# A change to a kernel

A Trainium2 kernel in raw Bass. Each change is traced through the code before it is run; then its result is given, and at the end why.

## The inputs

From the reference program:

~~~python
kernel_name = 'mk_perceiver_d2_seqx_r8_2aa58b'
~~~

The reference program's inputs, by name, type and shape:

~~~text
x: float32 [8, 32, 512]
ctx_4096: float32 [8, 512, 512]
mask_1x1xSxS2_ff0: float32 [1, 1, 32, 512]
L0_xattn_Wq: float32 [512, 4096]
L0_xattn_Wk: float32 [512, 1024]
L0_xattn_Wv: float32 [512, 1024]
L0_xattn_Wo: float32 [4096, 512]
L0_xattn_q_norm_w: float32 [128]
L0_xattn_k_norm_w: float32 [128]
L0_attn_up_w: float32 [128, 512]
L0_attn_gate_w: float32 [128, 512]
L0_attn_local_point: float32 [128]
L0_attn_local_approx_output: float32 [512, 128]
L0_attn_fuse_weight: float32 [512, 128, 6]
L0_attn_discount_factor: float32 [6]
L0_attn_ffn_gate_w: float32 [1248, 512]
L0_attn_ffn_up_w: float32 [1248, 512]
L0_attn_ffn_down_w: float32 [512, 1248]
L0_ffn_w1q: float32 [1376, 128]
L0_ffn_a1: float32 [2, 512]
L0_ffn_b1: float32 [1376, 2]
L0_ffn_w3q: float32 [1376, 128]
L0_ffn_a3: float32 [2, 512]
L0_ffn_b3: float32 [1376, 2]
L0_ffn_w2q: float32 [512, 344]
L0_ffn_a2: float32 [2, 1376]
L0_ffn_b2: float32 [512, 2]
L1_xattn_Wq: float32 [4096, 512]
L1_xattn_Wk: float32 [1024, 512]
L1_xattn_Wv: float32 [1024, 512]
L1_xattn_Wo: float32 [512, 4096]
L1_xattn_q_norm_w: float32 [128]
L1_xattn_k_norm_w: float32 [128]
L1_attn_Wq: float32 [512, 512]
L1_attn_Wk: float32 [128, 512]
L1_attn_Wv: float32 [128, 512]
L1_attn_Wo: float32 [512, 512]
L1_ffn_gate_w: float32 [16, 512]
L1_ffn_w_gate_up: float32 [16, 256, 512]
L1_ffn_w_down: float32 [16, 512, 128]
L1_ffn_shared_w_gate_up: float32 [1024, 512]
L1_ffn_shared_w_down: float32 [512, 512]
~~~

## The kernel

This version passes the check below. Parts that the changes do not touch are left out, as marked.

~~~python
from contextlib import ExitStack
import numpy as np
import concourse.bass as bass
from concourse import mybir
ALU = mybir.AluOpType
ACT = mybir.ActivationFunctionType
AX = mybir.AxisListType
F32 = mybir.dt.float32
F32R = mybir.dt.float32r
P = 128
B, SEQ, D = 8, 32, 512
TOK = B * SEQ
TT = TOK // P
BT = P // SEQ
DC = D // P
CTX = 512
# ... lines 17 to 19 left out
UNIT_H = 4
UNITS = B * KVH // UNIT_H
UW = UNIT_H * HD
# ... lines 23 to 28 left out
def need(eng, sem, value):
    if isinstance(value, int) and value <= 0:
        return
    eng.wait_ge(sem, value)
# ... lines 33 to 36 left out
def as_f32(ap):
    return ap.bitcast(F32)
class Space:
# ... lines 40 to 50 left out
    def twins(self, name, shape):
        if self.region is not None:
            return self.region.twins(name, shape)
        at = self.nc.sbuf_base
        raw = self.sb(name, shape)
# ... lines 56 to 60 left out
        sem = self.nc.alloc_semaphore(f"{self.tag}_{name}")
# ... lines 62 to 73 left out
        self.stage = stage
# ... lines 75 to 115 left out
class KeyValueWeights:
    HALVES = 2
# ... lines 118 to 120 left out
        self.raw, lo = s.twins("wkv_lo", [P, 4, DC * UW])
# ... lines 122 to 126 left out
    def part(self, ap, n):
        at, width = n % self.HALVES, DC * UW // self.HALVES
        return ap[:, self.order[n // self.HALVES], at * width:(at + 1) * width]
    def load(self, sp, i):
        sp.dma_start(self.raw[:, self.order[i], :], self.src[self.order[i]]).then_inc(self.loaded[i], 16)
# ... lines 132 to 135 left out
    def make_lo(self, dve, n):
        dve.wait_ge(self.hi_ready, n + 1)
        self.nc.vector.tensor_tensor(self.part(self.split[1], n), self.part(self.raw, n),
                                     as_f32(self.part(self.split[0], n)), ALU.subtract).then_inc(self.lo_ready, 1)
# ... lines 140 to 148 left out
def is_at(i, value):
    return isinstance(i, int) and i == value
# ... lines 151 to 182 left out
class Context:
# ... lines 184 to 186 left out
        self.raw, lo = s.twins("cT_lo", [P, CT, DC * P])
# ... lines 188 to 200 left out
    def make_lo(self, dve, b, k):
        dve.wait_ge(self.hi_ready, CT * b + k + 1)
        self.nc.vector.tensor_tensor(self.split[1][:, k, :], self.raw[:, k, :],
                                     as_f32(self.split[0][:, k, :]), ALU.subtract).then_inc(self.lo_ready, 1)
    def wait_tile(self, pe, b, k):
        pe.wait_ge(self.lo_ready, CT * b + k + 1)
class OutputWeights:
# ... lines 208 to 218 left out
    def raw(self, n):
# ... lines 220 to 222 left out
    def load(self, sp, n):
        sp.dma_start(self.raw(n), self.src[n]).then_inc(self.loaded[n % self.RING], 16)
# ... lines 225 to 229 left out
    def make_lo(self, dve, i):
        hi, lo = self.tile(i // 2)
        dve.wait_ge(self.hi_ready, i + 1)
        self.nc.vector.tensor_tensor(self.half(lo, i), self.half(self.raw(i // 2), i), as_f32(self.half(hi, i)),
                                     ALU.subtract).then_inc(self.lo_ready, 1)
    def wait_tile(self, pe, n):
        pe.wait_ge(self.lo_ready, 2 * n + 2)
class OutputProjection:
    PARTS = [(n, t) for n in range(4) for t in range(TT)] + [(n, t) for t in range(TT) for n in range(4, 8)]
    RING = 4
    def __init__(self, nc, s, x, oT, wo, context, ybank, ot_ready, v_proj):
        self.nc, self.x, self.oT, self.wo, self.ybank = nc, x, oT, wo, ybank
# ... lines 242 to 245 left out
        self.added = s.sem("y_added")
# ... lines 247 to 260 left out
    def make_lo(self, dve, q):
        dve.wait_ge(self.o_hi, q + 1)
        self.nc.vector.tensor_tensor(self.place(self.split[1], q), self.heads(q),
                                     as_f32(self.place(self.split[0], q)), ALU.subtract).then_inc(self.o_lo, 1)
# ... lines 265 to 274 left out
    def add(self, dve, t):
        dve.wait_ge(self.used, len(self.PARTS) - (TT - 1 - t) * 4)
        self.nc.vector.tensor_tensor(self.x[:, t, :], self.x[:, t, :], self.ybank[t],
                                     ALU.add).then_inc(self.added, 1)
def queries(layer, ctx, banks, ahead=None):
# ... lines 280 to 328 left out
    def place(act, n):
        if n < 0:
            return
        bank = tbank[n % 2][:, :]
# ... lines 333 to 347 left out
    def sync(sp):
# ... lines 349 to 369 left out
        if vl is not None:
            sp.wait_ge(vl_ready, 2 * TT)
            sp.wait_ge(vl_rest, 2 * TT)
            for part in range(2):
                sp.dma_start(g["vlat_dram"][part].rearrange("(t p) n -> p t n", p=P),
                             as_f32(vl[:, part, :, :])).then_inc(vl_stored, 16)
    def gpsimd(pool):
# ... lines 377 to 385 left out
        for n in range(NN):
# ... lines 387 to 393 left out
            nc.gpsimd.tensor_tensor(ms[:, k, :], ss[:, k, :], const[:, 1, :], ALU.add).then_inc(meaned, 1)
# ... lines 395 to 397 left out
    def tensor(pe):
# ... lines 399 to 406 left out
        def project(t, wt, bank, before=None):
# ... lines 408 to 414 left out
        for n in range(N0):
            tile, t = divmod(n, TT)
            def before(c):
# ... lines 418 to 426 left out
            project(t, stream.tile(tile), pbank[n % SLOTS], before).then_inc(projected, 1)
# ... lines 428 to 444 left out
    def scalar(act):
        def first_tile(half):
            stream.make_hi(act, 0, half, projected, TT)
        if ahead:
            lora.scalar(act, mix, first_tile)
        for t in range(TT):
            if first:
                for c in (2 * t, 2 * t + 1):
                    stream.make_first_hi(act, c)
            ln.make_hi(act, t)
        def square(n):
            k = n % SLOTS
            act.wait_ge(projected, n + 1)
            need(act, summed, n - 1)
            nc.scalar.activation(sq[:, k % 2, :], pbank[k][:], ACT.Square, scale=HD ** -0.5).then_inc(squared, 1)
        act.wait_ge(norm_ready, 2)
        for n in range(N0):
            tile, t = divmod(n, TT)
            if t == 0 and tile + 1 < NQ:
                for half in range(2):
                    stream.make_hi(act, tile + 1, half, projected, TT)
            square(n)
            place(act, n - LAG)
            if kv_half(n) is not None:
                kvw.make_hi(act, kv_half(n))
            if tile == NQ - 1 and not NL:
                for k in (2 * t, 2 * t + 1):
                    context.make_hi(act, 0, k)
        for j in range(NL):
            square(N0 + j)
            place(act, N0 + j - LAG)
            kvw.make_hi(act, 2 * kvw.HALVES + j)
        if NL:
            for j in range(2 * TT):
                half, t = divmod(j, TT)
                context.make_hi(act, 0, j)
                act.wait_ge(vl_proj, j + 1)
                if j == 0:
                    act.wait_ge(stream.lo_ready, 2 * (NQ - stream.skip))
                nc.scalar.activation(vl[:, 0, t, half * UW:(half + 1) * UW], pbank[j][:],
                                     ACT.Copy).then_inc(vl_ready, 1)
                if j < LAG:
                    place(act, NN - LAG + j)
        else:
            place(act, NN - LAG)
    def vector(dve):
        def head_norm():
            dve.wait_ge(small_loaded, 16)
            nc.vector.tensor_tensor(nk[:, 2:3], nk[:, 0:1], nk[:, 1:2], ALU.mult).then_inc(norm_ready, 1)
            dve.wait_ge(norm_ready, 1)
            nc.vector.tensor_scalar(nk[:, 3:4], nk[:, 2:3], HD ** -0.5, None,
                                    ALU.mult).then_inc(norm_ready, 1)
        def first_tile(half):
            stream.make_lo(dve, 0, half)
        if ahead:
            lora.vector(dve, mix, head_norm, first_tile)
            lora.add(dve, 0)
            dve.wait_ge(lora.added, 1)
# ... lines 503 to 505 left out
            dve.wait_ge(lora.added, 2)
# ... lines 507 to 526 left out
        def sums(n):
# ... lines 528 to 530 left out
            nc.vector.tensor_reduce(ss[:, k, :], heads(sq[:, k % 2, :]), AX.X,
                                    ALU.add).then_inc(summed, 1)
        def normalise(n):
# ... lines 534 to 538 left out
            nc.vector.tensor_tensor(heads(xn[:, k, :]), heads(pbank[k][:, :]),
                                    rstd[:, k, :].unsqueeze(2).broadcast_to([P, UNIT_H, HD]),
                                    ALU.mult).then_inc(normed, 1)
# ... lines 542 to 558 left out
        if NL:
            for j in range(2 * TT):
# ... lines 561 to 563 left out
                nc.vector.tensor_tensor(vl[:, 1, t, half * UW:(half + 1) * UW], pbank[j][:],
                                        as_f32(vl[:, 0, t, half * UW:(half + 1) * UW]),
                                        ALU.subtract).then_inc(vl_rest, 1)
# ... lines 567 to 579 left out
SD = D // SH
SKW = SKV * SD
SHALF = P // SEQ
# ... lines 583 to 585 left out
class Region:
    def __init__(self, nc, tag, start, end):
        self.nc, self.tag, self.at, self.end = nc, tag, -(-start // 64) * 64, end
# ... lines 589 to 599 left out
    def twins(self, name, shape):
        at = self.at
        return self.sb(name, shape), self.nc.alloc_sbuf_tensor_at(f"{self.tag}_{name}_r", shape, F32R, offset=at)
    def split(self, name, shape):
        at = self.at
        raw = self.sb(name + "_raw", shape)
        return raw, (self.sb(name + "_hi", shape, F32R),
                     self.nc.alloc_sbuf_tensor_at(f"{self.tag}_{name}_lo", shape, F32R, offset=at))
class LayerNormSteps:
# ... lines 609 to 628 left out
    def root(self, pool, t):
        pool.wait_ge(self.eps_added, 1)
        pool.wait_ge(self.mv_done, t + 1)
        self.nc.gpsimd.tensor_scalar(self.rstd[:, t, 0:1], self.mv[:, t, 1:2], EPS_LN, None,
                                     ALU.add).then_inc(self.eps_added, 1)
# ... lines 634 to 636 left out
    def normalise(self, dve, t):
        dve.wait_ge(self.rstd_done, t + 1)
        self.nc.vector.tensor_scalar(self.xn[:, t, :], self.x[:, t, :], self.mv[:, t, 0:1],
                                     self.rstd[:, t, 1:2], ALU.subtract, ALU.mult).then_inc(self.normed, 1)
# ... lines 641 to 648 left out
    def bank(self, t):
        return self.banks[t][:, :].rearrange("p (c k) -> p c k", c=DC)
    def make_hi(self, act, t):
        act.wait_ge(self.transposed, t + 1)
        self.nc.scalar.activation(self.part(0, t), self.bank(t), ACT.Copy).then_inc(self.hi_ready, 1)
    def make_lo(self, dve, t):
        dve.wait_ge(self.hi_ready, t + 1)
        self.nc.vector.tensor_tensor(self.part(1, t), self.bank(t), as_f32(self.part(0, t)),
                                     ALU.subtract).then_inc(self.lo_ready, 1)
class SelfAttention:
    NG = BT * SKV
    QK = D + SKW
    def __init__(self, nc, s, g, a, spare, early, late, banks):
# ... lines 662 to 701 left out
        self.y_done, self.added = s.sem("s_y_done"), s.sem("s_added")
# ... lines 703 to 712 left out
    def place_values(self, sp):
        for t in range(TT):
# ... lines 715 to 719 left out
            for f in range(2):
                for h in range(SHALF):
                    at = (f * SHALF + h) * SD
# ... lines 723 to 730 left out
    def kv_split_lo(self, dve):
        dve.wait_ge(self.kv_hi, 1)
        self.nc.vector.tensor_tensor(self.wkv[1][:], self.kv_raw[:], as_f32(self.wkv[0][:]),
                                     ALU.subtract).then_inc(self.kv_lo, 1)
    def half(self, ap, i):
        return ap[:, i * DC * D // 2:(i + 1) * DC * D // 2]
    def wide_hi(self, act, n):
        i = n % 2
        raw, pair, loaded = (self.q_raw, self.wq, self.q_loaded) if n < 2 else (self.o_raw, self.wo, self.o_loaded)
        act.wait_ge(loaded, 16)
        self.nc.scalar.activation(self.half(pair[0], i), self.half(raw, i), ACT.Copy).then_inc(self.qo_hi, 1)
    def wide_lo(self, dve, n):
        i = n % 2
        raw, pair = (self.q_raw, self.wq) if n < 2 else (self.o_raw, self.wo)
        dve.wait_ge(self.qo_hi, n + 1)
        self.nc.vector.tensor_tensor(self.half(pair[1], i), self.half(raw, i), as_f32(self.half(pair[0], i)),
                                     ALU.subtract).then_inc(self.qo_lo, 1)
# ... lines 748 to 753 left out
    def tensor(self, pe):
        nc, ln = self.nc, self.ln
        def product(t, w, n, at, chunks=range(DC)):
# ... lines 757 to 796 left out
        def turn_p(g):
            t, i = g // 2, g % 2
            pe.wait_ge(self.e_done, g + 1)
            for j in range(BT):
                at = (i * BT + j) * SHALF
# ... lines 802 to 852 left out
    def ybank(self, t):
# ... lines 854 to 857 left out
    def scalar(self, act, after):
        nc = self.nc
        def copy_v(t):
            act.wait_ge(self.proj, t + 1)
            nc.scalar.activation(self.v[:, t, :], self.wide[t][:, D + SKW:D + 2 * SKW], ACT.Copy).then_inc(self.v_read, 1)
        def place_q(t):
            act.wait_ge(self.qk_tr, t + 1)
            nc.scalar.activation(self.qT[:, t, :, :, :],
                                 self.first[t][:, :].rearrange("p (r b n) -> p b r n", r=SREP, b=BT),
                                 ACT.Copy).then_inc(self.q_read, 1)
        def exponential(g):
            act.wait_ge(self.e_in, g + 1)
            half = self.groups(self.p, g)
            nc.scalar.activation(half, half, ACT.Exp, scale=SD ** -0.5).then_inc(self.e_done, 1)
        def place_p(g):
            t, i = g // 2, g % 2
            act.wait_ge(self.p_tr, g + 1)
            nc.scalar.activation(self.pT[:, t, i * BT:(i + 1) * BT, :],
                                 (self.first, self.second)[t][i][:, :].rearrange("p (i n) -> p i n", i=BT),
                                 ACT.Copy).then_inc(self.pt_read, 1)
        def copy_o(t):
            act.wait_ge(self.o_done, 2 * t + 2)
            nc.scalar.activation(self.oraw[:, t, :], self.wide[t][:, 0:D], ACT.Copy).then_inc(self.o_read, 1)
        def o_hi(t):
            act.wait_ge(self.o_ready, t + 1)
            nc.scalar.activation(self.oT[0][:, t, :, :], self.o[:, t, :, :], ACT.Copy).then_inc(self.o_hi, 1)
        copy_v(0)
        self.ln.make_hi(act, 1)
        after.first_hi(act)
        place_q(0)
        copy_v(1)
        place_q(1)
        exponential(0)
        place_p(0)
        exponential(1)
        place_p(1)
        exponential(2)
        exponential(3)
        copy_o(0)
        place_p(2)
        place_p(3)
        o_hi(0)
        copy_o(1)
        o_hi(1)
    def vector(self, dve, after):
# ... lines 903 to 914 left out
        def rope_sum(t):
            nc.vector.tensor_tensor(self.qk[:, t, :, :], source(t), table(0, 0, SD), ALU.mult).then_inc(self.turned, 1)
            dve.wait_ge(self.turned, t + 1)
            nc.vector.tensor_tensor(self.qk[:, t, :, :], self.qk[:, t, :, :], self.rot[:, t, :, :],
                                    ALU.add).then_inc(self.roped, 1)
        def key_blocks(t):
            dve.wait_ge(self.qk_tr, t + 1)
            nc.vector.tensor_tensor(
                self.kT[:, t, :, :, :],
                self.second[t][:, 0:P].rearrange("p (b n) -> p b n", b=BT).unsqueeze(2).broadcast_to([P, BT, SKV, SEQ]),
                self.blocks[:, :].unsqueeze(1).unsqueeze(3).broadcast_to([P, BT, SKV, SEQ]), ALU.mult).then_inc(self.k_read, 1)
        def shifted(g):
# ... lines 927 to 931 left out
            nc.vector.tensor_tensor(self.groups(self.p, g), scores,
                                    self.groups(self.mx, g).unsqueeze(2).broadcast_to([P, self.NG // 2, SEQ]),
                                    ALU.subtract).then_inc(self.e_in, 1)
        def sums(t):
            dve.wait_ge(self.e_done, 2 * t + 2)
            nc.vector.tensor_reduce(self.sm[:, t, :], self.p[:, t, :, :], AX.X, ALU.add).then_inc(self.summed, 1)
# ... lines 938 to 944 left out
        def normalised(t):
# ... lines 946 to 949 left out
            nc.vector.tensor_tensor(self.o[:, t, :, :].rearrange("p r (b n) -> p r b n", b=BT),
                                    by_repeat(self.wide[t][:, D:2 * D]), by_repeat(self.oraw[:, t, :]),
                                    ALU.mult).then_inc(self.o_ready, 1)
        def o_rest(t):
            dve.wait_ge(self.o_hi, t + 1)
            nc.vector.tensor_tensor(self.oT[1][:, t, :, :], self.o[:, t, :, :], as_f32(self.oT[0][:, t, :, :]),
                                    ALU.subtract).then_inc(self.o_lo, 1)
# ... lines 957 to 979 left out
    def add(self, dve, t):
        dve.wait_ge(self.y_done, t + 1)
        self.nc.vector.tensor_tensor(self.x[:, t, :], self.x[:, t, :], self.ybank(t)[:, :],
                                     ALU.add).then_inc(self.added, 1)
def attend(layer, ctx, banks, border, follow=None, then=None):
# ... lines 985 to 1044 left out
    after = None
    if follow is not None:
        spare = layer.spare
        after = SelfAttention(nc, s, g, follow, spare,
                              Region(nc, "s", start, layer.zone[1]), Region(nc, "s", kvw.start, kvw.end),
                              {"first": (vbank, ktbank), "second": kbank, "wide": (sbank, pobanks)})
# ... lines 1051 to 1122 left out
    def gpsimd(pool):
        def step(b, hf):
            _, _, u = parts(b, hf)
            opening = is_at(b, 0) and hf == 0
            at = 2 if opening else 0
# ... lines 1128 to 1130 left out
            for k in range(CT):
# ... lines 1132 to 1141 left out
                nc.gpsimd.tensor_tensor(ms[:, k % 2, :], ss[:, k % 2, :], const[:, 1, :],
                                        ALU.add).then_inc(k_mean, 1)
# ... lines 1144 to 1146 left out
                if k == at:
                    nc.gpsimd.tensor_tensor(flat(q[1]), mine, as_f32(flat(q[0])),
                                            ALU.subtract).then_inc(q_lo, 1)
                    if tail:
                        latent_keys(b, hf, u)
        def latent_keys(b, hf, u):
# ... lines 1153 to 1158 left out
            nc.gpsimd.tensor_tensor(kT[1][:, hf, :, CTX:KEYS], own, as_f32(kT[0][:, hf, :, CTX:KEYS]),
                                    ALU.subtract).then_inc(kl_lo, 1)
# ... lines 1161 to 1284 left out
    def scalar(act):
# ... lines 1286 to 1303 left out
        def tail_heads(a, k, bank):
# ... lines 1305 to 1308 left out
            for row in range(2):
                nc.scalar.activation(pTs[row * ROWS:(row + 1) * ROWS, k % 2, :],
                                     bank[0:SEQ, TAIL_T:TAIL_T + P], ACT.Copy).then_inc(pt_tail, 1)
# ... lines 1312 to 1369 left out
    def vector(dve):
        def lo_of_k(n, kb, kk):
            dve.wait_ge(kt_hi, n + 1)
            nc.vector.tensor_tensor(kT[1][:, kb, :, kk * P:(kk + 1) * P],
                                    ktbank[:, :].rearrange("p (h n) -> p h n", h=UNIT_H),
                                    as_f32(kT[0][:, kb, :, kk * P:(kk + 1) * P]),
                                    ALU.subtract).then_inc(kt_lo, 1)
# ... lines 1377 to 1379 left out
        def maximum(a, k, bank):
# ... lines 1381 to 1383 left out
            else:
                nc.vector.tensor_tensor_reduce(
                    out=sm[:, k % 2, :], in0=bank[:, 0:CTX], in1=mask[:], scale=-1.0, scalar=3.4e38,
                    op0=ALU.add, op1=ALU.min, accum_out=nmax[:, k:k + 1]).then_inc(m_done, 1)
# ... lines 1388 to 1398 left out
        def ot_place(a, b, hf, kk, bank):
            dve.wait_ge(o_done, a + 1)
            nc.vector.tensor_copy(
                qT[:, bass.ds(b, 1), (hf * UNIT_H + kk) * GROUP:(hf * UNIT_H + kk + 1) * GROUP, :]
                .rearrange("p b h q -> p (b h q)"),
                bank[:, 0:P]).then_inc(ot_ready, 1)
        def step(b, hf):
            attends, lags, u = parts(b, hf)
            for k in range(CT):
# ... lines 1408 to 1415 left out
                nc.vector.tensor_reduce(ss[:, k % 2, :],
                                        sq[:, :].rearrange("p (h d) -> p h d", h=UNIT_H),
                                        AX.X, ALU.add).then_inc(k_summed, 1)
# ... lines 1419 to 1430 left out
                need(dve, kt_done, n - 1)
                nc.vector.tensor_tensor(
# ... lines 1433 to 1435 left out
                    ALU.mult).then_inc(k_normed, 1)
# ... lines 1437 to 1444 left out
                if is_at(b, 0) and hf == 0 and k < LATE:
                    kvw.make_lo(dve, EARLY + k)
                if hf == 1 and k > 0 and not is_at(b, B - 1):
                    context.make_lo(dve, b + 1, k - 1)
                if hf == 0 and k == 0 and not is_at(b, 0):
# ... lines 1450 to 1457 left out
        def finish():
# ... lines 1459 to 1482 left out
            out.add(dve, 0)
            if then:
                dve.wait_ge(out.added, 1)
# ... lines 1486 to 1489 left out
            if after is not None:
                dve.wait_ge(out.added, 1)
# ... lines 1492 to 1495 left out
            out.add(dve, 1)
            dve.wait_ge(out.added, TT)
# ... lines 1498 to 1502 left out
class GatedTiles:
    RING = 4
    GU = 2 * DC * P
    WIDTH = GU + D
    def __init__(self, nc, s, xT, homes, gubank, ybank):
        self.nc, self.xT, self.gubank, self.ybank = nc, xT, gubank, ybank
        self.stage = homes["stage"].sb("stage", [P, self.RING, self.WIDTH])
        self.gu = homes["gu"].pair("gu", [P, 2, self.GU])
        self.dn = homes["dn"].pair("dn", [P, 2, D])
        self.sg = homes["act"].sb("sg", [P, 2, TOK])
        self.a = homes["act"].sb("a", [P, 2, TOK])
        self.raw = homes["act"].sb("raw", [P, TOK])
# ... lines 1515 to 1518 left out
        self.dn_hi_sem = s.sem("dn_hi")
        self.dn_lo_sem = s.sem("dn_lo")
        self.gu_done_sem = s.sem("gu_done")
        self.silu_done_sem = s.sem("silu_done")
        self.a_raw_sem = s.sem("a_raw")
        self.a_done_sem = s.sem("a_done")
        self.act_hi_sem = s.sem("act_hi")
        self.act_lo_sem = s.sem("act_lo")
        self.down_done_sem = s.sem("down_done")
    def load(self, sp, src, f, k):
        need(sp, self.dn_lo_sem, f - self.RING + 1)
        sp.dma_start(self.stage[:, k, :], src).then_inc(self.loaded[k], 16)
    def gu_hi(self, act, f, i, k):
        act.wait_ge(self.loaded[k], i * 16 + 16)
        need(act, self.gu_done_sem, f - 1)
        self.nc.scalar.activation(self.gu[0][:, k % 2, :], self.stage[:, k, :self.GU],
                                  ACT.Copy).then_inc(self.gu_hi_sem, 1)
    def gu_lo(self, dve, f, k):
        dve.wait_ge(self.gu_hi_sem, f + 1)
        self.nc.vector.tensor_tensor(self.gu[1][:, k % 2, :], self.stage[:, k, :self.GU],
                                     as_f32(self.gu[0][:, k % 2, :]), ALU.subtract).then_inc(self.gu_lo_sem, 1)
    def scalar(self, act, f, i, k, last, ahead=False):
        nc, h = self.nc, k % 2
        if not last and not ahead:
            self.gu_hi(act, f + 1, i + (k + 1) // self.RING, (k + 1) % self.RING)
        act.wait_ge(self.gu_done_sem, f + 1)
        need(act, self.a_done_sem, f - 1)
        nc.scalar.activation(self.sg[:, h, :], self.gubank[h][:, 0:TOK], ACT.Silu).then_inc(self.silu_done_sem, 1)
        need(act, self.down_done_sem, f - 1)
        nc.scalar.activation(self.dn[0][:, h, :], self.stage[:, k, self.GU:], ACT.Copy).then_inc(self.dn_hi_sem, 1)
        act.wait_ge(self.a_done_sem, f + 1)
        nc.scalar.activation(self.act[0][:, h, :], self.a[:, h, :], ACT.Copy).then_inc(self.act_hi_sem, 1)
    def vector(self, dve, f, k, last, combine=None, ahead=False):
        nc, h = self.nc, k % 2
        if not last and not ahead:
            self.gu_lo(dve, f + 1, (k + 1) % self.RING)
        dve.wait_ge(self.silu_done_sem, f + 1)
        need(dve, self.act_hi_sem, f - 1)
        if combine is None:
            nc.vector.tensor_tensor(self.a[:, h, :], self.sg[:, h, :], self.gubank[h][:, TOK:2 * TOK],
                                    ALU.mult).then_inc(self.a_done_sem, 1)
        else:
            bank, sem, value, before = combine
            nc.vector.tensor_tensor(self.raw[:], self.sg[:, h, :], self.gubank[h][:, TOK:2 * TOK],
                                    ALU.mult).then_inc(self.a_raw_sem, 1)
            dve.wait_ge(sem, value)
            dve.wait_ge(self.a_raw_sem, before + 1)
            nc.vector.tensor_tensor(self.a[:, h, :], self.raw[:], bank, ALU.mult).then_inc(self.a_done_sem, 1)
        dve.wait_ge(self.dn_hi_sem, f + 1)
        nc.vector.tensor_tensor(self.dn[1][:, h, :], self.stage[:, k, self.GU:], as_f32(self.dn[0][:, h, :]),
                                ALU.subtract).then_inc(self.dn_lo_sem, 1)
# ... lines 1570 to 1575 stand in the diff
        pe.wait_ge(self.gu_lo_sem, f + 1)
        need(pe, self.a_done_sem, f - 1)
        for part in range(2):
            for c in range(DC):
                at = (part * DC + c) * P
                last = mm3(nc, self.gubank[h][:, part * TOK + lo:part * TOK + hi],
                           tuple(w[:, h, at:at + P] for w in self.gu),
                           tuple(v[:, c, lo:hi] for v in self.xT), c == 0, c == DC - 1)
            if part == 0 and between is not None:
                between()
        if half != 0:
            last.then_inc(self.gu_done_sem, 1)
    def down(self, pe, f, k, start, stop, first_half=None):
        nc, h = self.nc, k % 2
# ... lines 1590 to 1595 stand in the diff
                last.then_inc(first_half, 1)
        last.then_inc(self.down_done_sem, 1)
def split_tile(nc, act=None, dve=None, dst=None, src=None, hi_done=None, lo_done=None):
    if act is not None:
        nc.scalar.activation(dst[0], src, ACT.Copy).then_inc(hi_done, 1)
    else:
        nc.vector.tensor_tensor(dst[1], src, as_f32(dst[0]), ALU.subtract).then_inc(lo_done, 1)
class Mixer:
    NT = TAYLOR + 1
    def __init__(self, nc, s, g, a, early, late, banks):
        self.nc, self.s, self.x, self.a = nc, s, g["x"], a
        self.NF = a["mix_ffn"].shape[0]
        NT = self.NT
        assert NT <= self.NF - 2
        self.G = GatedTiles(nc, s, None, {"stage": early, "gu": early, "dn": late, "act": late},
                            banks["gate"], banks["y"])
        self.prepare = early.start, early.at
        self.praw, pw_lo = early.twins("pw_lo", [P, 2 * DC * P])
        self.pw = early.sb("pw_hi", [P, 2 * DC * P], F32R), pw_lo
        self.G.xT = early.pair("xT", [P, DC, TOK])
# ... lines 1616 to 1634 left out
        self.t_done, self.added = s.sem("t_done"), s.sem("added")
    def orders_at(self, f):
        i = f - (self.NF - 4)
        return range(i * self.NT // 4, (i + 1) * self.NT // 4)
    def load_first(self, sp):
        a, G = self.a, self.G
# ... lines 1641 to 1645 left out
    def sync(self, sp):
        a, G = self.a, self.G
        sp.dma_start(self.traw[:], a["mix_out"]).then_inc(self.t_loaded, 16)
        for f in range(G.RING, self.NF):
# ... lines 1650 to 1652 left out
        G, nc = self.G, self.nc
# ... lines 1654 to 1661 left out
    def early_lo(self, dve, i):
        if i == 2:
            dve.wait_ge(self.pw_hi, 1)
            self.nc.vector.tensor_tensor(self.pw[1][:], self.praw[:], as_f32(self.pw[0][:]),
                                         ALU.subtract).then_inc(self.pw_lo, 1)
# ... lines 1667 to 1676 left out
    def polynomial(self, pool):
# ... lines 1678 to 1687 left out
        chain(nc.gpsimd.tensor_tensor(keep[:, 2, :], keep[:, 0, :], keep[:, 1, :], ALU.mult))
        before = term[:, 0, :]
        for m in range(1, TAYLOR + 1):
            chain(nc.gpsimd.tensor_tensor(power[:, m - 1, :], before, self.delta[:], ALU.mult))
            before = power[:, m - 1, :]
            if m > TAYLOR_MIN:
                chain(nc.gpsimd.tensor_tensor(keep[:, m % 2, :], before, keep[:, 2, :], ALU.mult))
                before = keep[:, m % 2, :]
            last = nc.gpsimd.tensor_scalar(term[:, m, :], before, self.factor[:, m - 1:m], None, ALU.mult)
        last.then_inc(self.terms_done, 1)
    def tensor(self, pe):
        nc, G, ln, NF, NT = self.nc, self.G, self.ln, self.NF, self.NT
        def project(t):
            pe.wait_ge(ln.lo_ready, t + 1)
            pe.wait_ge(self.pw_lo, 1)
            for part in range(2):
                for c in range(DC):
                    at = (part * DC + c) * P
                    to = part * TOK + t * P
                    last = mm3(nc, self.mbank[:, to:to + P], tuple(w[:, at:at + P] for w in self.pw),
# ... lines 1708 to 1714 left out
        for f in range(NF):
# ... lines 1716 to 1719 left out
        G.down(pe, NF - 1, (NF - 1) % G.RING, False, False)
        pe.wait_ge(self.term_lo, NT)
        pe.wait_ge(self.tw_lo, NT)
        for t in range(TT):
            for m in range(NT):
                last = mm3(nc, G.ybank[t][:, :], tuple(v[:, m, t * P:(t + 1) * P] for v in self.terms),
                           tuple(w[:, m, :] for w in self.tw), False, m == NT - 1)
            last.then_inc(self.t_done, 1)
    def scalar(self, act):
        nc, G, ln, NF, NT = self.nc, self.G, self.ln, self.NF, self.NT
        for t in range(TT):
            ln.make_hi(act, t)
        act.wait_ge(self.m_proj, 1)
        nc.scalar.activation(self.term[:, 0, :], self.mbank[:, TOK:2 * TOK], ACT.Copy).then_inc(self.m_read, 1)
        for f in range(NF):
            G.scalar(act, f, f // G.RING, f % G.RING, f == NF - 1, f == 0)
            if f == 1:
                act.wait_ge(self.t_loaded, 16)
            if 1 <= f <= NT:
                nc.scalar.activation(self.tw[0][:, f - 1, :], self.traw[:, f - 1, :], ACT.Copy).then_inc(self.tw_hi, 1)
            if f == NF - 4:
                act.wait_ge(self.terms_done, 1)
            if f >= NF - 4:
                for m in self.orders_at(f):
                    nc.scalar.activation(self.terms[0][:, m, :], self.term[:, m, :], ACT.Copy).then_inc(self.term_hi, 1)
    def vector(self, dve):
        nc, G, ln, NF, NT = self.nc, self.G, self.ln, self.NF, self.NT
        ln.moments(dve, 1)
        ln.normalise(dve, 1)
        ln.make_lo(dve, 1)
        dve.wait_ge(self.m_read, 1)
        nc.vector.tensor_scalar(self.delta[:], self.mbank[:, 0:TOK], self.point[:, 0:1], None,
                                ALU.subtract).then_inc(self.m_read, 1)
        for f in range(NF):
            G.vector(dve, f, f % G.RING, f == NF - 1, None, f == 0)
            if 1 <= f <= NT:
                dve.wait_ge(self.tw_hi, f)
                nc.vector.tensor_tensor(self.tw[1][:, f - 1, :], self.traw[:, f - 1, :],
                                        as_f32(self.tw[0][:, f - 1, :]), ALU.subtract).then_inc(self.tw_lo, 1)
            if f >= NF - 4:
                for m in self.orders_at(f):
                    dve.wait_ge(self.term_hi, m + 1)
                    nc.vector.tensor_tensor(self.terms[1][:, m, :], self.term[:, m, :],
                                            as_f32(self.terms[0][:, m, :]), ALU.subtract).then_inc(self.term_lo, 1)
    def add(self, dve, t):
        dve.wait_ge(self.t_done, t + 1)
        self.nc.vector.tensor_tensor(self.x[:, t, :], self.x[:, t, :], self.G.ybank[t][:, :],
                                     ALU.add).then_inc(self.added, 1)
# ... lines 1768 to 1773 left out
class Lora:
# ... lines 1775 to 1777 left out
    def __init__(self, nc, s, g, a, early, prepare, late, rest, banks):
# ... lines 1779 to 1792 left out
        self.sg = late.sb("sg", [P, 2, TOK])
# ... lines 1794 to 1800 left out
        self.gubank, self.lbank, self.sbank, self.ybank = banks["gate"], banks["low"], banks["sum"], banks["y"]
# ... lines 1802 to 1814 left out
        self.y_done, self.added = s.sem("y_done"), s.sem("added")
# ... lines 1816 to 1826 left out
    def gpsimd(self, pool, mix):
        nc, hs, hid = self.nc, self.hs, self.hid
        pool.wait_ge(mix.G.dn_lo_sem, mix.NF)
# ... lines 1830 to 1833 left out
        for m in range(LORA_M):
            for r in range(1, LORA_REP):
# ... lines 1836 to 1839 left out
                nc.gpsimd.tensor_tensor(hs[:, m, :], hid[:, f - 1, :] if r == 1 else hs[:, m, :],
                                        hid[:, f, :], ALU.add).then_inc(self.hs_added, 1)
    def tensor(self, pe):
# ... lines 1843 to 1848 left out
        def low_in(t):
            pe.wait_ge(ln.lo_ready, t + 1)
            pe.wait_ge(self.a_lo, 1)
            at = TOK + t * P
# ... lines 1853 to 1911 left out
    def scalar(self, act, mix, next_tile):
        nc, third = self.nc, self.third
        act.wait_ge(self.early_loaded, 48)
        act.wait_ge(mix.G.gu_done_sem, mix.NF)
        act.wait_ge(mix.G.dn_lo_sem, mix.NF)
        nc.scalar.activation(self.aw[0][:], self.araw[:], ACT.Copy).then_inc(self.a_hi, 1)
        for m in range(LORA_M):
            nc.scalar.activation(third(self.gw[0], m), third(self.graw, m), ACT.Copy).then_inc(self.g_hi, 1)
            nc.scalar.activation(third(self.bs, m), third(self.braw, m), ACT.Copy).then_inc(self.b_hi, 1)
        act.wait_ge(self.d_loaded, 16)
        nc.scalar.activation(self.dw[0][:], self.draw[:], ACT.Copy).then_inc(self.d_hi, 1)
        act.wait_ge(self.small_loaded, 32)
        nc.scalar.activation(self.b2s[:], self.b2raw[:], ACT.Copy).then_inc(self.b2_hi, 1)
        for t in range(TT):
            self.ln.make_hi(act, t)
        act.wait_ge(self.xs_sum, TT)
        nc.scalar.activation(self.xsT[0][:], self.sbank[:, 0:TOK], ACT.Copy).then_inc(self.xs_hi, 1)
        act.wait_ge(self.la_done, TT)
        nc.scalar.activation(self.las[0:2 * QUAD, :], self.lbank[0:2 * QUAD, TOK:2 * TOK], ACT.Copy,
                             scale=0.5).then_inc(self.la_hi, 1)
        def split_sum(m):
            act.wait_ge(self.hs_added, (m + 1) * self.ADDS)
            nc.scalar.activation(self.hss[0][:, m, :], self.hs[:, m, :], ACT.Copy).then_inc(self.hs_hi, 1)
        for f in range(LORA_F):
            act.wait_ge(self.gu_done, f + 1)
            need(act, self.hid_done, f - 1)
            nc.scalar.activation(self.sg[:, f % 2, :], self.gubank[f % 2][:, 0:TOK], ACT.Silu).then_inc(self.silu_done, 1)
            if f >= LORA_REP and f % LORA_REP == 1:
                split_sum(f // LORA_REP - 1)
            if f in (6, 8):
                next_tile(f // 2 - 3)
        act.wait_ge(self.l2_done, 1)
        act.wait_ge(self.l2_zero, 1)
        for i in range(2):
            nc.scalar.activation(self.l2s[i * QUAD:i * QUAD + LORA_R, :], self.lbank[0:LORA_R, 0:TOK], ACT.Copy,
                                 scale=0.5).then_inc(self.l2_hi, 1)
        split_sum(LORA_M - 1)
    def vector(self, dve, mix, head_norm, next_tile):
        nc, third, ln = self.nc, self.third, self.ln
        def gate_rest(m):
            dve.wait_ge(self.g_hi, m + 1)
            nc.vector.tensor_tensor(third(self.gw[1], m), third(self.graw, m), as_f32(third(self.gw[0], m)),
                                    ALU.subtract).then_inc(self.g_lo, 1)
        def low_out_rest(m):
            lo = self.bs[QUAD:2 * QUAD]
            dve.wait_ge(self.b_hi, m + 1)
            nc.vector.tensor_tensor(third(lo, m), third(self.braw[QUAD:2 * QUAD], m), third(as_f32(lo), m),
                                    ALU.subtract).then_inc(self.b_lo, 1)
        def sum_rest(m):
            dve.wait_ge(self.hs_hi, m + 1)
            nc.vector.tensor_tensor(self.hss[1][:, m, :], self.hs[:, m, :], as_f32(self.hss[0][:, m, :]),
                                    ALU.subtract).then_inc(self.hs_lo, 1)
        dve.wait_ge(self.a_hi, 1)
        nc.vector.tensor_tensor(self.aw[1][:], self.araw[:], as_f32(self.aw[0][:]), ALU.subtract).then_inc(self.a_lo, 1)
# ... lines 1966 to 1968 left out
        mix.add(dve, 0)
        dve.wait_ge(mix.added, 1)
# ... lines 1971 to 1973 left out
        mix.add(dve, 1)
        dve.wait_ge(mix.added, 2)
# ... lines 1976 to 1979 left out
        nc.vector.tensor_tensor(self.dw[1][:], self.draw[:], as_f32(self.dw[0][:]), ALU.subtract).then_inc(self.d_lo, 1)
        ln.make_lo(dve, 1)
        dve.wait_ge(self.xs_hi, 1)
        nc.vector.tensor_tensor(self.xsT[1][:], self.sbank[:, 0:TOK], as_f32(self.xsT[0][:]),
                                ALU.subtract).then_inc(self.xs_lo, 1)
        lo = self.b2s[QUAD:2 * QUAD]
        dve.wait_ge(self.b2_hi, 1)
        nc.vector.tensor_tensor(lo, self.b2raw[QUAD:2 * QUAD], as_f32(lo), ALU.subtract).then_inc(self.b2_lo, 1)
        dve.wait_ge(self.la_hi, 1)
        nc.vector.scalar_tensor_tensor(out=self.las[2 * QUAD:3 * QUAD, :], in0=self.lbank[0:QUAD, TOK:2 * TOK],
                                       scalar=0.5, in1=as_f32(self.las[0:QUAD, :]), op0=ALU.mult,
                                       op1=ALU.subtract).then_inc(self.la_lo, 1)
        low_out_rest(2)
        for f in range(LORA_F):
            dve.wait_ge(self.silu_done, f + 1)
            nc.vector.tensor_tensor(self.hid[:, f, :], self.sg[:, f % 2, :], self.gubank[f % 2][:, TOK:2 * TOK],
                                    ALU.mult).then_inc(self.hid_done, 1)
# ... lines 1997 to 2003 left out
        nc.vector.scalar_tensor_tensor(out=self.l2s[2 * QUAD:2 * QUAD + LORA_R, :], in0=self.lbank[0:LORA_R, 0:TOK],
                                       scalar=0.5, in1=as_f32(self.l2s[0:LORA_R, :]), op0=ALU.mult,
                                       op1=ALU.subtract).then_inc(self.l2_lo, 1)
        sum_rest(LORA_M - 1)
    def add(self, dve, t):
        dve.wait_ge(self.y_done, t + 1)
        self.nc.vector.tensor_tensor(self.x[:, t, :], self.x[:, t, :], self.ybank[t][:, :],
                                     ALU.add).then_inc(self.added, 1)
EXPERTS = 16
SHARED_T = 4
# ... lines 2014 to 2017 left out
class Experts:
    E = EXPERTS
    NF = SHARED_T + EXPERTS
    LO = 32
    ROWS = LO + EXPERTS
    def __init__(self, nc, s, g, a, spare, queries, context, early, late, banks):
        E = self.E
        self.nc, self.x, self.ident, self.a = nc, g["x"], g["ident"], a
        assert SHARED_T == GatedTiles.RING and self.NF % GatedTiles.RING == 0
# ... lines 2027 to 2032 left out
        self.G = GatedTiles(nc, s, queries.pair("xT", [P, DC, TOK]),
                            {"stage": queries, "gu": context, "dn": early, "act": late}, banks["gate"], banks["y"])
# ... lines 2035 to 2056 left out
        self.y_first, self.added, self.stored = s.sem("y_first"), s.sem("added"), s.sem("stored")
# ... lines 2058 to 2066 left out
            sp.dma_start(self.mine[row:row + E, :], a["ident"][0:E, 0:E]).then_inc(self.r_loaded, 16)
    def load(self, sp, f, k):
        self.G.load(sp, self.a["e_w"][bass.ds(f, 1), :, :].rearrange("a p n -> p (a n)"), f, k)
    def load_rest(self, sp):
        G = self.G
        for k in range(2, G.RING):
            self.load(sp, k, k)
        def step(i):
            for k in range(G.RING):
                self.load(sp, G.RING * i + k, k)
        with sp.Fori(1, self.NF // G.RING) as i:
            step(i)
# ... lines 2079 to 2086 stand in the diff
        act.wait_ge(self.constant_set, 2)
        self.nc.scalar.activation(self.ones[:], self.ones_raw[:], ACT.Copy).then_inc(self.rounded, 1)
        self.G.gu_hi(act, 0, 0, 0)
    def first_lo(self, dve):
        dve.wait_ge(self.rounded, 1)
        self.nc.vector.tensor_tensor(self.rw[1][:], self.rraw[:], as_f32(self.rw[0][:]), ALU.subtract).then_inc(self.r_lo, 1)
        self.G.gu_lo(dve, 0, 0)
    def gpsimd(self, pool, self_y):
        pool.wait_ge(self_y, 1)
        self.nc.gpsimd.memset(self.combT[:].bitcast(F32), 0.0).then_inc(self.constant_set, 1)
        self.ln.power(pool)
        for t in range(TT):
            self.ln.root(pool, t)
    def tensor(self, pe):
        nc, G, E, ln = self.nc, self.G, self.E, self.ln
# ... lines 2102 to 2106 left out
        def step(i):
            for k in range(G.RING):
                f = G.RING * i + k
                if not is_at(i, 0):
# ... lines 2111 to 2113 left out
                    pe.wait_ge(G.a_done_sem, f - 1)
# ... lines 2115 to 2118 left out
                if is_at(f, G.RING - 2):
# ... lines 2120 to 2123 left out
                if not is_at(f, 0):
                    G.down(pe, f - 1, (k - 1) % G.RING, is_at(f, 1), False)
# ... lines 2126 to 2138 left out
        router(1)
        pe.wait_ge(self.rounded, 2)
        peeled(pe, self.NF // G.RING, step)
        G.down(pe, self.NF - 1, (self.NF - 1) % G.RING, False, True, self.y_first)
    def scalar(self, act):
        nc, G, E = self.nc, self.G, self.E
        def exponentials():
            act.wait_ge(self.nmx_done, 1)
            for t in range(TT):
                nc.scalar.activation(self.pe[:, t, :], self.rbank[:, t * E:(t + 1) * E], ACT.Exp,
                                     bias=self.nmx[:, t:t + 1], accum_out=self.tot[:, t:t + 1]).then_inc(self.exp_done, 1)
# ... lines 2150 to 2156 stand in the diff
        exponentials()
        peeled(act, self.NF // G.RING, step)
    def vector(self, dve, attention):
        nc, G, E, ln = self.nc, self.G, self.E, self.ln
        links = [0]
        def link(ins):
            ins.then_inc(self.chain, 1)
            links[0] += 1
            dve.wait_ge(self.chain, links[0])
        def wide(ap):
            return ap.unsqueeze(2).broadcast_to([P, TT, E])
# ... lines 2168 to 2173 left out
        def probabilities():
            dve.wait_ge(self.exp_done, TT)
            link(nc.vector.reciprocal(self.inv[:], self.tot[:]))
            link(nc.vector.tensor_tensor(prob[:], self.pe[:], wide(self.inv[:, :]), ALU.mult))
        def choose(r, left):
            link(nc.vector.tensor_reduce(best[:, r, :], left[:], AX.X, ALU.max))
            link(nc.vector.tensor_tensor(tmp[:], left[:], wide(best[:, r, :]), ALU.is_equal))
            link(nc.vector.tensor_tensor(tmp[:], tmp[:], ranks, ALU.mult))
            link(nc.vector.tensor_reduce(top[:], tmp[:], AX.X, ALU.max))
            link(nc.vector.tensor_tensor(hot[:, r, :, :], tmp[:], wide(top[:, :]), ALU.is_equal))
        def weigh():
            link(nc.vector.tensor_tensor(top[:], best[:, 0, :], best[:, 1, :], ALU.add))
            link(nc.vector.reciprocal(top[:], top[:]))
            link(nc.vector.tensor_tensor(hot[:, 0, :, :], hot[:, 0, :, :], wide(best[:, 0, :]), ALU.mult))
            link(nc.vector.tensor_tensor(hot[:, 1, :, :], hot[:, 1, :, :], wide(best[:, 1, :]), ALU.mult))
            link(nc.vector.tensor_tensor(tmp[:], hot[:, 0, :, :], hot[:, 1, :, :], ALU.add))
            nc.vector.tensor_tensor(self.comb[:], tmp[:], wide(top[:, :]), ALU.mult).then_inc(self.comb_done, 1)
        def route(f):
            if f == 0:
                link(nc.vector.tensor_scalar(tmp[:], hot[:, 0, :, :], -2.0, None, ALU.mult))
                link(nc.vector.tensor_tensor(self.rest[:], prob[:], tmp[:], ALU.add))
# ... lines 2195 to 2197 left out
        def stack_weights():
# ... lines 2199 to 2202 left out
            nc.vector.tensor_tensor(self.combT[self.LO:self.ROWS, :], self.rbank[0:E, 0:TOK],
                                    as_f32(self.combT[0:E, :]), ALU.subtract).then_inc(self.comb_read, 1)
            dve.wait_ge(self.comb_read, 2)
        def spread(i):
            four = bass.ds(G.RING * i, G.RING)
            nc.vector.tensor_tensor(self.diag[:, four, :],
                                    as_f32(self.combT[:, :]).unsqueeze(1).broadcast_to([self.ROWS, G.RING, TOK]),
                                    self.mine[:, four].unsqueeze(2).broadcast_to([self.ROWS, G.RING, TOK]),
                                    ALU.mult).then_inc(self.diag_done, 1)
        def step(i):
            for k in range(G.RING):
                f = G.RING * i + k
                e = f - SHARED_T
                combine = None if is_at(i, 0) else (self.cbank[k % 2][:, 0:TOK], self.cast_done, e + 1, e)
# ... lines 2217 to 2223 stand in the diff
                    spread(i)
        attention.add(dve, 0)
        dve.wait_ge(attention.added, 1)
        ln.moments(dve, 0)
        ln.normalise(dve, 0)
        attention.add(dve, 1)
        dve.wait_ge(attention.added, 2)
        ln.moments(dve, 1)
        ln.make_lo(dve, 0)
        ln.normalise(dve, 1)
        ln.make_lo(dve, 1)
        shifts()
        G.gu_lo(dve, 1, 1)
        probabilities()
        choose(0, prob)
        peeled(dve, self.NF // G.RING, step)
# ... lines 2240 to 2246 stand in the diff
        x = s.sb("x", [P, TT, D])
        ident = s.sb("ident", [P, P])
        stage, stage_r = s.twins("stage", [P, 2, UNIT_H * (CTX + SEQ)])
        v_dram = nc.dram_tensor("s_v_dram", (TT, P, SKW), F32).ap()
        vlat_lo = nc.dram_tensor("vlat_lo_dram", (TOK, 2 * UW), F32).ap()
        g = {"x": x, "ident": ident, "stage": stage[:, :, 0:DC * UW], "stage_r": stage_r[:, :, 0:DC * UW],
             "stage_all": stage_r, "vlat_dram": (a["vlat_dram"], vlat_lo), "v_dram": v_dram, "a": a}
        L0 = {"wkv": a["l0_wkv"], "wq": a["l0_wq"], "wo": a["l0_wo"], "norm": a["l0_norm"], "ctx": a["ctx"], "mask": None,
              "first": True}
        L1 = {"wkv": a["l1_wkv"], "wq": a["l1_wq"], "wo": a["l1_wo"], "norm": a["l1_norm"], "ctx": a["ctx"], "mask": a["mask"],
              "first": False}
        k, v, kt, sb, po = (s.ps(name, n) for name, n in (("kbanks", 2), ("vbank", 1), ("ktbank", 1), ("sbank", 2),
                                                          ("pobanks", 2)))
        def bank(pair, i):
            return pair[:, i * 512:(i + 1) * 512]
        attention = {"k": k, "v": v, "kt": kt, "s": sb, "po": po}
        slots = [v, kt, bank(sb, 0), bank(sb, 1)]
        turn = [bank(po, i) for i in range(2)]
        y = [bank(k, i) for i in range(2)]
# ... lines 2266 to 2353 left out
def lay_out_rest(i, o):
    def tile_gud(gate, up, down):
# ... lines 2356 to 2360 left out
        out[:n, GatedTiles.GU:] = down.T
# ... lines 2362 to 2385 left out
    for at in (0, QUAD):
        la[:, at:at + LORA_R] = i["L0_ffn_a1"].T
        la[:, at + LORA_R:at + 2 * LORA_R] = i["L0_ffn_a3"].T
# ... lines 2389 to 2403 left out
    sg, su = np.split(i["L1_ffn_shared_w_gate_up"], 2)
    sd = i["L1_ffn_shared_w_down"]
    tiles = [tile_gud(sg[k:k + P], su[k:k + P], sd[:, k:k + P]) for k in range(0, SHARED_T * P, P)]
# ... lines 2407 to 2447 left out
~~~

## The check

Each version is built for the chip and then run in the instruction-level simulator with its race detector on. The run must end, and the outputs must be finite and agree with the reference within bounds. A version can fail by a data race, a semaphore race, a deadlock, NaN or inf, wrong values, a read of memory that it has not written, or a refusal by the build. The simulator fills memory that was never written with NaN and refuses most reads of bytes that still belong to an earlier tile. The race detector takes semaphore waits and drains, with what follows from them, as order. Queue order serves between TensorE's matmuls and transposes, except in the row-tile case below; on another engine it does not order a compute instruction's write after an earlier compute instruction's read, whatever the distance. It also counts as data races, when nothing orders them, two engines on one PSUM bank and 32-partition quadrant, reads included; two matmuls from different row tiles of one tiling mode into one bank and quadrant; and two Pool instructions in which different Q7 cores both read or both write the same 16 partitions, the cores being counted from each operand's start partition. A wait on an engine's compute instruction covers its earlier compute instructions. Most reads of SBUF or PSUM bytes last written under another tensor's name are refused, padding included.

## Change 1, to the kernel above

~~~diff
--- before.py
+++ after.py
@@ -1570,6 +1570,39 @@
         dve.wait_ge(self.act_hi_sem, f + 1)
         nc.vector.tensor_tensor(self.act[1][:, h, :], self.a[:, h, :], as_f32(self.act[0][:, h, :]),
                                 ALU.subtract).then_inc(self.act_lo_sem, 1)
+    def scalar_end(self, act, f, k):
+        nc, h = self.nc, k % 2
+        need(act, self.down_done_sem, f - 1)
+        nc.scalar.activation(self.dn[0][:, h, :], self.stage[:, k, self.GU:], ACT.Copy).then_inc(self.dn_hi_sem, 1)
+        act.wait_ge(self.gu_done_sem, f + 1)
+        need(act, self.a_done_sem, f - 1)
+        for t in range(TT):
+            at = slice(t * P, (t + 1) * P)
+            nc.scalar.activation(self.sg[:, h, at], self.gubank[h][:, at], ACT.Silu).then_inc(self.silu_done_sem, 1)
+        for t in range(TT):
+            at = slice(t * P, (t + 1) * P)
+            act.wait_ge(self.a_done_sem, f + 1 + t)
+            nc.scalar.activation(self.act[0][:, h, at], self.a[:, h, at], ACT.Copy).then_inc(self.act_hi_sem, 1)
+    def vector_end(self, dve, f, k, combine):
+        nc, h = self.nc, k % 2
+        bank, sem, value, before = combine
+        dve.wait_ge(self.dn_hi_sem, f + 1)
+        nc.vector.tensor_tensor(self.dn[1][:, h, :], self.stage[:, k, self.GU:], as_f32(self.dn[0][:, h, :]),
+                                ALU.subtract).then_inc(self.dn_lo_sem, 1)
+        dve.wait_ge(self.act_hi_sem, f - 1)
+        for t in range(TT):
+            at = slice(t * P, (t + 1) * P)
+            dve.wait_ge(self.silu_done_sem, f + 1 + t)
+            nc.vector.tensor_tensor(self.raw[:, at], self.sg[:, h, at], self.gubank[h][:, TOK + t * P:TOK + (t + 1) * P],
+                                    ALU.mult).then_inc(self.a_raw_sem, 1)
+            dve.wait_ge(sem, value)
+            dve.wait_ge(self.a_raw_sem, before + 1 + t)
+            nc.vector.tensor_tensor(self.a[:, h, at], self.raw[:, at], bank[:, at], ALU.mult).then_inc(self.a_done_sem, 1)
+        for t in range(TT):
+            at = slice(t * P, (t + 1) * P)
+            dve.wait_ge(self.act_hi_sem, f + 1 + t)
+            nc.vector.tensor_tensor(self.act[1][:, h, at], self.a[:, h, at], as_f32(self.act[0][:, h, at]),
+                                    ALU.subtract).then_inc(self.act_lo_sem, 1)
     def gate_up(self, pe, f, k, half=None, between=None):
         nc, h = self.nc, k % 2
         lo, hi = (0, TOK) if half is None else (half * P, (half + 1) * P)
@@ -1590,6 +1623,8 @@
         pe.wait_ge(self.act_lo_sem, f + 1)
         pe.wait_ge(self.dn_lo_sem, f + 1)
         for t in range(TT):
+            if t and first_half is not None:
+                pe.wait_ge(self.act_lo_sem, f + 1 + t)
             last = mm3(nc, self.ybank[t][:, :], tuple(v[:, h, t * P:(t + 1) * P] for v in self.act),
                        tuple(w[:, h, :] for w in self.dn), start, stop)
             if t == 0 and first_half is not None:
@@ -2079,8 +2114,13 @@
     def store(self, sp):
         for t in range(TT):
             sp.wait_ge(self.added, t + 1)
-            sp.dma_start(self.a["out"][t * P:(t + 1) * P, :], self.x[:, t, :]).then_inc(self.stored, 16)
-        sp.wait_ge(self.stored, 16 * TT)
+            cols = self.columns(t)
+            sp.dma_start(self.a["out"][t * P:(t + 1) * P, cols], self.x[:, t, cols]).then_inc(self.stored, 16)
+        sp.wait_ge(self.added, TT + 1)
+        sp.dma_start(self.a["out"][P:TOK, D // 2:D], self.x[:, 1, D // 2:D]).then_inc(self.stored, 16)
+        sp.wait_ge(self.stored, 16 * (TT + 1))
+    def columns(self, t):
+        return slice(0, D // 2) if t == TT - 1 else slice(0, D)
     def first_hi(self, act):
         act.wait_ge(self.r_loaded, 64)
         self.nc.scalar.activation(self.rw[0][:], self.rraw[:], ACT.Copy).then_inc(self.rounded, 1)
@@ -2150,7 +2190,10 @@
         def step(i):
             for k in range(G.RING):
                 f = G.RING * i + k
-                G.scalar(act, f, i, k, is_at(f, self.NF - 1), is_at(f, 0))
+                if is_at(f, self.NF - 1):
+                    G.scalar_end(act, f, k)
+                else:
+                    G.scalar(act, f, i, k, False, is_at(f, 0))
         G.gu_hi(act, 1, 0, 1)
         for t in range(TT):
             self.ln.make_hi(act, t)
@@ -2217,7 +2260,10 @@
                 if is_at(f, G.RING - 1):
                     stack_weights()
                     spread(0)
-                G.vector(dve, f, k, is_at(f, self.NF - 1), combine, is_at(f, 0))
+                if is_at(f, self.NF - 1):
+                    G.vector_end(dve, f, k, combine)
+                else:
+                    G.vector(dve, f, k, False, combine, is_at(f, 0))
                 if is_at(i, 0):
                     route(f)
                 if k == 1 and not is_at(i, 0) and not is_at(i, self.NF // G.RING - 1):
@@ -2240,7 +2286,9 @@
         dve.wait_ge(self.y_first, 1)
         nc.vector.tensor_tensor(self.x[:, 0, :], self.x[:, 0, :], G.ybank[0][:, :], ALU.add).then_inc(self.added, 1)
         dve.wait_ge(G.down_done_sem, self.NF)
-        nc.vector.tensor_tensor(self.x[:, 1, :], self.x[:, 1, :], G.ybank[1][:, :], ALU.add).then_inc(self.added, 1)
+        for cols in (slice(0, D // 2), slice(D // 2, D)):
+            nc.vector.tensor_tensor(self.x[:, 1, cols], self.x[:, 1, cols], G.ybank[1][:, cols],
+                                    ALU.add).then_inc(self.added, 1)
 def build_program(nc, **a):
     with ExitStack() as ctx:
         s = Space(nc, ctx, "g")
~~~

### Trace

1. Hunks in order.
   - New `scalar_end` and `vector_end` on `GatedTiles`: the last tile's Silu, multiply, hi and lo are split into two 128-column halves. They touch `sg`, `a`, `raw`, `act`, `dn`, `stage`, `gubank[h]`, the combine bank and the semaphores silu_done, a_raw, a_done, act_hi, act_lo, dn_hi, dn_lo, gu_done, down_done and the combine's `sem`.
   - `down`: an extra `act_lo_sem` wait for t = 1 when `first_half` is given.
   - `store`: three DMAs, and `columns` is new.
   - `Experts.scalar` and `Experts.vector` steps pick the end forms at f = NF-1.
   - Final add of x tile 1 splits into two column halves.

2. Constants: E = 16, SHARED_T = 4, NF = 20, RING = 4, so f = 19, i = 4, k = 3, h = 1. TOK = 256, TT = 2, P = 128. `is_at(f, self.NF - 1)` needs an int. The definition of `peeled`, called here as `peeled(act, self.NF // G.RING, step)`, is not printed. The old code already passed `is_at(f, self.NF - 1)` as `last`, and `last` had to be True at f = 19, or `gu_hi(f + 1)` would wait for tile 20, whose load never comes. So the last trip has an int i and the end form runs. For a register i, `is_at` is False and the old form runs with `last` False, as before.

3. ACT at f = 19. The old order was gu_done wait, Silu, dn_hi, a_done wait, act hi. Now dn_hi comes first: `need(act, self.down_done_sem, f - 1)` waits down_done >= 18, so downs 0..17 are done. dn[0][:,1] was last read by down(17): free. Is the stage[3] GU: part loaded? gu_hi(19) ran in scalar(18) after `act.wait_ge(self.loaded[k], i * 16 + 16)`, covering the whole row. Does hoisting close a circle? PE's down(17) is issued before gate_up(19) or just around it; in the step, `G.down(pe, f - 1, ...)` follows the gate_up of f, so down(17) comes in step 18, ahead of gate_up(19). down(17) needs act_lo 18, supplied by DVE in vector(17). No circle.

4. Silu halves: after gu_done >= 20 and a_done >= 18. sg[:,1] was last read by the multiply of f = 17. With combine, that multiply posts a_raw and the a_done increment follows it on DVE after the a_raw wait; a_done 18 covers f = 17. The silu counts become 20 and 21. Gubank[1] is read by ACT; does DVE read the same bank at the same time? Silu t = 1 reads `gubank[1][:, 128:256]` on ACT, while DVE, after `dve.wait_ge(self.silu_done_sem, f + 1 + t)` with t = 0, value 20, reads `gubank[1][:, 256:384]`. The bank holds gate in 0..255 and up in 256..511: 512 fp32 values, one 2 KiB bank, same quadrants.

5. Does anything order Silu t = 1 against DVE's first multiply? ACT issues Silu 0 then Silu 1 back to back with no wait on DVE between them: the only waits, gu_done and a_done >= 18, precede both. Of the Silus, DVE's raw multiply t = 0 requires only silu_done 20, which Silu 0 posts. Silu 1 posts 21, awaited only at t = 1. The waits on `sem, value` come after the multiply. Hence ACT's read of columns 128:256 and DVE's read of columns 256:384 are unordered.

6. Is `self.gubank[h]` really one bank? Indices run to `2 * TOK` = 512 on a pair entry, and gate_up writes `part * TOK + lo`. In the printed build, `def bank(pair, i): return pair[:, i * 512:(i + 1) * 512]` slices banks of 512 fp32 columns, and turn and the last two slots are such slices. The gate entry in the banks dictionary is left out, but a 512-column fp32 slice aligned to 512 is exactly a bank. Could gate and up halves fall in different banks through a custom view? The `[h][:, TOK:2*TOK]` form on a 512-wide slice says otherwise. The Trainium skill's PSUM page states that two engines on one bank and quadrant collide, VectorE and ScalarE reads included, even at disjoint columns. The check counts reads too.

7. Did the old code avoid this? There, one Silu covered 0:TOK, and the multiply waited silu_done f+1, after which ACT did not touch gubank[h] until f + 2. So the old form kept them apart and the change opens the overlap.

8. Remaining places. a_raw: `before` = e = 15, since e = f - 4, so waits 16 and 17; posts through f = 18 number 15 and the new ones make 16 and 17. Matches. a_done: 20, 21; act_hi: DVE waits 20, 21. `dve.wait_ge(self.act_hi_sem, f - 1)` is 18, so act hi(17) has read a[:,1]. raw[:, 0:128] is rewritten after the a multiply of f = 18, which read it on DVE. Is that write after read covered? DVE's wait on act_hi 19, made in vector(18) for act lo, follows ACT's wait for a_done 19. That closes it.

9. act[0][:,1] is overwritten after down_done >= 18, waited earlier on ACT. act[1][:,1] on DVE: act_hi 20 comes after that ACT wait, so it is ordered. dn[1][:,1]: dn_hi 20 follows down_done 18. act_lo reaches 20 and 21.

10. `down` at f = 19: waits act_lo 20, dn_lo 20, then for t = 1 act_lo 21. Only the final call prints `self.y_first`, and the other Experts calls pass none. No other act_lo wait for 21. Other users of silu_done, a_raw, a_done, act_hi and act_lo after f = 19: none printed.

11. PE against the gubank reads: gate_up(19) finished by gu_done 20; nothing later writes there. The combine bank, `self.cbank[1]`, is read only by DVE at this point. DVE reads ybank[0] after y_first while PE writes ybank[1], another bank, as before.

12. Store: added reaches 1 after x tile 0, 2 after tile 1 columns 0:256, 3 after columns 256:512. The DMAs wait 1, 2, 3 with `columns(0)` full and `columns(1)` the first half. `stored` 48 = 16 * 3 is one total wait. `P:TOK` with `D // 2:D` matches shape [128, 256]. The two DVE adds touch disjoint columns. No fault.

13. Weighing: counts, hazards and stores hold, and values would be right. The one fault is ACT's second Silu reading bank gubank[1] while DVE, released by the first Silu, reads the same bank and quadrants. No wait orders the pair in either direction. The race detector is forecast to report that PSUM bank conflict; nothing earlier in the kernel is changed to fail before it.

Verdict before the run: it fails with a data race (chance of passing: 4 in 100).

### Result

The version failed with a data race.

~~~text
PsumBankConflict: PSUM bank conflict (core 0): DVE READ(g_pobanks) and the earlier Activation READ(g_pobanks) both use PSUM bank 7, partitions 0-31, and nothing orders them: the earlier instruction is Activation instruction #1225 and engine DVE is only synchronized with Activation instructions through #1224.
Prior Instruction I-8370 : ACT Activation out=[dt.float32@e_sg_729_set+384:[[512, 128], [1, 128]]] in=[dt.float32@g_pobanks_set+640:[[1024, 128], [1, 128]], 0, 1, 0] func=ActivationFunctionType.Silu  update:S[e_silu_done]++1
Current Instruction I-10552 : DVE TensorTensor wait:S[e_silu_done]>=20 out=[dt.float32@e_raw_731_set:[[256, 128], [1, 128]]] in=[dt.float32@e_sg_729_set+256:[[512, 128], [1, 128]], dt.float32@g_pobanks_set+768:[[1024, 128], [1, 128]]] op=AluOpType.mult  update:S[e_a_raw]++1
~~~

## Trying a fix

Step 5 found it: Activation #1225 is the second Silu (gate columns 128:256, `g_pobanks` offset 640), and DVE, synchronized through #1224 by `e_silu_done` >= 20, multiplies from offset 768 in PSUM bank 7. The first multiply has to wait for both Silus, count 21.

~~~diff
--- before.py
+++ after.py
@@ -1593,5 +1593,5 @@
         for t in range(TT):
             at = slice(t * P, (t + 1) * P)
-            dve.wait_ge(self.silu_done_sem, f + 1 + t)
+            dve.wait_ge(self.silu_done_sem, f + TT)
             nc.vector.tensor_tensor(self.raw[:, at], self.sg[:, h, at], self.gubank[h][:, TOK + t * P:TOK + (t + 1) * P],
                                     ALU.mult).then_inc(self.a_raw_sem, 1)
~~~

With f = 19 and TT = 2 both multiplies wait for 21, the last count ACT posts, so ACT has left gubank[1] before DVE reads it. Neither Silu waits on anything the multiplies post beyond a_done 18, so no circle arises. The halves of the multiply, hi, lo, down product and store stay split. The remaining risk is a second fault in those halves that this one hid; the counts and the reuse of raw and act hold on recount. Chance of passing: 92 in 100.

The patched version passed the check.

The run confirms that holding the first multiply until both Silus are done clears the conflict, and the check reports no second fault behind it; the patched version was not run on a chip. The patch cures the fault with no more order than one bank allows. It gives up the overlap of the second Silu with the first multiply, so the split Silu no longer releases DVE early; the other splits stay.

## Why change 1 failed

The check's description decides the case, and the Trainium skill's PSUM page agrees: two engines on one bank and quadrant collide, reads included, even at disjoint columns. Before the change a single Silu over `0:TOK` posted the count that DVE awaited, so ACT had left the bank.

A chip would be harmed if the reads overlap: that page measured ScalarE and VectorE reads together raising the error, mostly with wrong data.

The trace in hindsight. The forecast was right, and step 5 decided it.

One slip, also in step 5: "the only waits, gu_done and a_done >= 18, precede both". `need(act, self.down_done_sem, f - 1)` stands ahead of them too, also at 18. It leaves the finding intact, because it does not order ACT against DVE's new read.

Step 6 inferred a single bank with the gate entry left out; the message settles it. Step 2 rested on the unprinted `peeled`; the 128-column operands of both instructions show that the end form ran at f = 19. Step 11 relied on the unprinted home of `cbank`; the patched version passed with those reads in place.

The counts recounted in step 8, a_raw 16 and 17 after 15 earlier posts, and `stored` 48 in step 12 hold in the patched version as well.

To carry over. When one engine's pass over a PSUM bank is split and another engine is released onto that bank after the first piece, check whether the remaining pieces still read or write the same bank and quadrant; disjoint columns and read-only access do not help.
